# A change to a kernel

A Trainium2 kernel in raw Bass. Each change is traced through the code before it is run; then its result is given, and at the end why.

## The inputs

From the reference program:

~~~python
kernel_name = 'mk_prb_d1_jaxref_r8_7f5ccd'
~~~

The reference program's inputs, by name, type and shape:

~~~text
L0_attn_hidden_states: float32 [2, 1024, 512]
L0_attn_W_in: float32 [2048, 512]
L0_attn_conv_w: float32 [1024, 4]
L0_attn_conv_b: float32 [1024]
L0_attn_Wx: float32 [64, 1024]
L0_attn_dt_ln_w: float32 [32]
L0_attn_b_ln_w: float32 [16]
L0_attn_c_ln_w: float32 [16]
L0_attn_Wdt: float32 [1024, 32]
L0_attn_dt_bias: float32 [1024]
L0_attn_A: float32 [1024, 16]
L0_attn_D_param: float32 [1024]
L0_attn_W_out: float32 [512, 1024]
L0_ffn_W_gate: float16 [1792, 512]
L0_ffn_W_up: float16 [1792, 512]
L0_ffn_W_down: float16 [512, 1792]
~~~

## The kernel

This version passes the check below. Parts that the changes do not touch are left out, as marked.

~~~python
from contextlib import ExitStack
import concourse.bass as bass
from concourse import mybir
F32 = mybir.dt.float32
F32R = mybir.dt.float32r
F16 = mybir.dt.float16
ALU = mybir.AluOpType
ACT = mybir.ActivationFunctionType
AX = mybir.AxisListType
P = 128
BATCH, SEQ, H = 2, 1024, 512
D, N, TAPS, R = 1024, 16, 4, 32
M = 1792
T = 512
HALVES = SEQ // T
CHUNKS = BATCH * HALVES
TT = T // P
HT = H // P
DT = D // P
MT = M // P
G = 2
Q = DT // G
ST = T // G
SB = ST // P
LN_EPS, RMS_EPS = 1e-5, 1e-6
SSM = R + 2 * N
UP = T + TAPS - 1
DTR = 3 * R
JOBS = (
    {0: [("GT", 0, 0, 3)], 1: [("YT", i, i, i) for i in range(4)], 2: [("WO", 0, 0, 3)], 3: [("WO", 1, 0, 3)],
     4: [("WO", 2, 0, 3)], 5: [("WO", 3, 0, 3)], 6: [("GT", 1, 0, 3)], 7: [("Z", i, i, i) for i in range(4)],
     **{8 + i: [("GT", 2 + i, 0, 3)] for i in range(6)},
     14: [("UD", i, i, i) for i in range(4)], 15: [("XT", i, i, i) for i in range(4)]},
    {0: [("UT", 0, 0, 3)], **{1 + j: [("UT", 1 + j, 0, 2), ("YT", j, 3, 3)] for j in range(4)},
     **{5 + j: [("UT", 5 + j, 0, 2), ("UD", j, 3, 3)] for j in range(3)}, 8: [("WO", 0, 0, 3)], 9: [("WO", 1, 0, 3)],
     10: [("SSM", 0, 0, 3)], 11: [("UD", 3, 0, 0), ("DTT", 0, 3, 3)], 12: [("Z", i, i, i) for i in range(4)],
     13: [("WO", 2, 0, 2)], 14: [("WO", 3, 0, 2)]},
)
ORDER = tuple([(kind, i) for n in range(N) for kind, i, _, _ in jobs.get(n, [])] for jobs in JOBS)
STEP_OF = tuple({(kind, i): n for n in range(N) for kind, i, _, _ in jobs.get(n, [])} for jobs in JOBS)
QUARTER_OF = tuple({(kind, i): n * Q + q for n in range(N) for kind, i, q, _ in jobs.get(n, [])} for jobs in JOBS)
SOFT_STEP = (8, 13)
NORM_STEP = 9
def build(nc, x, w_in, conv_w, conv_b, w_x, dt_ln, b_ln, c_ln, w_dt, dt_bias, a_mat, d_par, w_out, w_gu, w_dn,
          b_rows, wdn_rows, out):
    with ExitStack() as ctx:
        def sb(name, shape, dt=F32):
            return ctx.enter_context(nc.sbuf_tensor(name, shape, dt))
        def bank(name):
            return ctx.enter_context(nc.psum_tensor(name, [P, 512], F32))
        def sem(name):
            return ctx.enter_context(nc.semaphore(name))
# ... lines 53 to 68 left out
        acc = sb("acc", [P, TT, H])
# ... lines 70 to 76 left out
        delta = sb("delta", [P, G, Q, T])
        du = sb("du", [P, G, Q, T])
# ... lines 79 to 108 left out
        HALF = MT // 2 * H
        wdn_stage = [z[:].rearrange("p g q t -> p (g q t)")[:, 0:HALF] for z in (delta, du)]
        pA = [bank(f"pA{i}") for i in range(2)]
        pT = [bank(f"pT{i}") for i in range(2)]
        pG = bank("pG")
        pO = [bank(f"pO{i}") for i in range(SB)]
        pX = bank("pX")
        s_const, s_wdn16, s_x = sem("consts_in"), sem("wdn16_in"), sem("x_in")
        s_win, s_gu, s_wd, s_brow = ([sem(f"{n}{i}") for i in range(2)] for n in ("win_in", "gu_in", "wdn_in", "brow_in"))
        s_wo, s_brows, s_out, s_stored = sem("wout_in"), sem("b_rows_stored"), sem("out_stored"), sem("wdn_stored")
        s_zeroed, s_ident, s_half, s_wdn, s_passed = (sem(n) for n in (
            "zeroed", "ident_done", "half_done", "wdn_rounded", "passed"))
        s_full, s_read = sem("side_bank_full"), sem("side_bank_read")
# ... lines 122 to 128 left out
        s_relu, s_soft, s_delta, s_du, s_ud = (sem(n) for n in ("z_relu", "soft", "delta", "du", "u_d"))
        s_b, s_keep, s_exp, s_scan, s_hT, s_stt = (sem(n) for n in (
            "b_done", "state_kept", "exp_done", "scan_done", "h_turned", "y_added"))
        s_up, s_tanh, s_v, s_hf, s_hhi, s_hlo, s_down, s_ffn = (sem(n) for n in (
            "up_done", "tanh_done", "v_done", "hf_done", "hhi_done", "hlo_done", "down_done", "ffn_added"))
        RING, ONE, BROW0 = 2, 1, 4
        N_SIDE = (len(ORDER[0]), len(ORDER[1]))
        def job(c, g, kind, i):
            return (c + 1) * sum(N_SIDE) + (N_SIDE[0] if g else 0) + ORDER[g].index((kind, i))
        def filled(k):
            return k + 1
        def emptied(k):
            return k + 1 + ONE
        def of_phase(ph, n, q=0, count=1):
            return ph * (N * count) + n * count + q + 1
        def unit(ph, n):
            return ph * MT + n + 1
        def silu(c, g, j):
            return (c + g) * (2 * DT) + (0 if g else DT) + j
        def phases(eng, phase):
            phase(-1, 0, False, False, False, True)
            phase(-1, 1, False, False, True, False)
            phase(0, 0, True, False, True, True)
            with eng.Fori(0, CHUNKS - 2) as c:
                phase(c, 1, True, True, True, False)
                phase(c + 1, 0, True, True, True, True)
            phase(CHUNKS - 2, 1, True, True, True, False)
            phase(CHUNKS - 1, 0, True, True, True, False)
            phase(CHUNKS - 1, 1, True, True, False, False)
            phase(CHUNKS, 0, False, True, False, False)
        def does(kind, post, work, ahead):
            return post if kind in ("YT", "WO") else ahead if kind == "XT" else work
        def ended(g, n, q, post, work, ahead):
            return [(kind, i) for m in range(N) for kind, i, _, last in JOBS[g].get(m, [])
                    if m * Q + last + 1 == n * Q + q and does(kind, post, work, ahead)]
        def scan_before(c, g):
            return not (isinstance(c, int) and c * G + g < 1)
        def plain(eng):
            eng.sem_inc(s_passed, 1)
# ... lines 168 to 173 left out
        def _(sp):
# ... lines 175 to 180 left out
            def load_win(c, g, j):
                k = silu(c, g, j)
                part = 0 if g else 1
                if not (isinstance(k, int) and k < 2):
                    before = (c, g, j - 2) if j >= 2 else (c, 0, j + DT - 2) if g else (c - 1, 1, j + DT - 2)
                    kind = "UT" if before[1] else "GT"
                    sp.wait_ge(s_full, filled(job(*before[:2], kind, before[2])))
                sp.dma_start(win[:, j % 2], w_in[j, part]).then_inc(s_win[j % 2], 16)
            def load_brow(c, g, n):
                ph = c * G + g
                sp.wait_ge(s_b, of_phase(ph, n - 2, 1, 2) + BROW0)
                sp.dma_start(brow[:, n % 2], b_rows[c, n].partition_broadcast(P)).then_inc(s_brow[n % 2], 16)
            def load_up(ph, n):
                sp.wait_ge(s_up, unit(ph, n - 2) + RING)
                sp.dma_start(wgu[:, n % 2], w_gu[n]).then_inc(s_gu[n % 2], 16)
            def load_down(ph, n):
                sp.wait_ge(s_down, unit(ph, n - 2) + RING)
                sp.dma_start(wdn[:, n % 2].bitcast(F32), wdn_rows[n]).then_inc(s_wd[n % 2], 16)
            def phase(c, g, scan, post, work, ahead):
                ph = c * G + g
                tiles = {STEP_OF[g][("UT" if g else "GT", j)]: j for j in range(DT)} if work else {}
                for n in range(-1, N):
                    if n == -1 and scan:
                        load_up(ph, 0)
                    if n == -1 and scan and ahead:
                        sp.wait_ge(s_xn, (c + 1) * TT)
                        plain(sp)
                        sp.dma_start(xin[:], x[c + 1]).then_inc(s_x, 16)
                    if n == -1 and post:
                        if not (isinstance(c, int) and (c, g) == (0, 1)):
                            sp.wait_ge(s_full, filled(job(c, 0, "WO", Q - 1) if g else job(c - 1, 1, "WO", Q - 1)))
                        first = 0 if g else Q
                        sp.dma_start(wout[:], w_out[:, first:first + Q]).then_inc(s_wo, 16)
                    if scan and n + 1 < N and n >= 0:
                        load_brow(c, g, n + 1)
                    if scan and 0 <= n and n + 1 < MT:
                        load_up(ph, n + 1)
                    if n >= 0 and n + 1 in tiles:
                        load_win(c, g, tiles[n + 1])
                    if scan and 0 <= n - 1 < MT:
                        if n == 1 and isinstance(ph, int) and ph == 0:
                            sp.wait_ge(s_stored, 32)
                        load_down(ph, n - 1)
                    if n == 4 and isinstance(c, int) and (c, g) == (-1, 1):
                        sp.wait_ge(s_wdn, 2)
                        for i in range(2):
                            sp.dma_start(wdn_rows[i * (MT // 2):(i + 1) * (MT // 2)].rearrange("m p h -> p m h"),
                                         wdn_stage[i].rearrange("p (m h) -> p m h", h=H)).then_inc(s_stored, 16)
                    if n == STEP_OF[1][("DTT", 0)] + 1 and g == 1 and work:
                        sp.wait_ge(s_read, emptied(job(c, 1, "DTT", 0)))
                        sp.dma_start(b_rows[c + 1], bT[DTR:DTR + N]).then_inc(s_brows, 16)
                    if n == N - 1 and work:
                        if g == 1:
                            sp.wait_ge(s_brows, (c + 2) * 16)
                            plain(sp)
                        load_brow(*((c + 1, 0) if g else (c, 1)), 0)
                    if n == N - 1 and g == 0 and ahead and not (isinstance(c, int) and c < 0):
                        load_win(c, 1, 0)
                    if n == N - 1 and g == 1 and work:
                        load_win(c + 1, 0, 0)
                    if post and g == 0 and n == STEP_OF[0][("WO", Q - 1)] + 2:
                        sp.wait_ge(s_read, emptied(job(c, 0, "WO", Q - 1)))
                        sp.dma_start(out[c - 1], acc[:]).then_inc(s_out, 16)
                    if scan and g == 0 and n == STEP_OF[0][("WO", Q - 1)] + 4:
                        sp.wait_ge(s_out, (c + 1) * 16)
                        plain(sp)
                        sp.dma_start(acc[:], x[c]).then_inc(s_acc, 16)
                plain(sp)
            phases(sp, phase)
            sp.wait_ge(s_out, (CHUNKS + 1) * 16)
        @block.gpsimd
        def _(pool):
            pool.sem_inc(s_b, BROW0)
            pool.sem_inc(s_keep, RING)
            pool.sem_inc(s_silu, RING)
            pool.sem_inc(s_hlo, RING)
            pool.memset(ident[:], 0.0).then_inc(s_zeroed, 1)
            pool.memset(state[:], 0.0).then_inc(s_zeroed, 1)
# ... lines 259 to 263 left out
            pool.wait_ge(s_half, 1)
            def make_b(c, g, n, half):
                ph = c * G + g
                if half == 0:
                    pool.wait_ge(s_brow[n % 2], (ph * (N // 2) + n // 2 + 1) * 16)
                qs = slice(half * (Q // 2), (half + 1) * (Q // 2))
                pool.tensor_tensor(b[:, n % 2, qs], du[:, g, qs], brow[:, n % 2].unsqueeze(1).broadcast_to([P, Q // 2, T]),
                                   ALU.mult).then_inc(s_b, 1)
            def keep_state(ph, g, n):
                pool.wait_ge(s_scan, of_phase(ph, n, Q - 1, Q) + RING)
                plain(pool)
                pool.tensor_copy(state[:, 1, g * Q:(g + 1) * Q, n:n + 1], h[:, n % 2, :, T - 1:T]).then_inc(s_keep, 1)
            def phase(c, g, scan, post, work, ahead):
                ph = c * G + g
                cc = c + 1
                def between(n):
                    if g == 1 and work:
                        j = n - STEP_OF[1][("UT", 0)]
                        if 0 < j <= DT:
                            pool.wait_ge(s_head, cc * DT + j)
                            pool.wait_ge(s_upad, cc * DT + j)
                            plain(pool)
                            pool.tensor_copy(carry[:, 1, j - 1], upad[:, (j - 1) % 2, T:UP]).then_inc(s_tail, 1)
                        if 0 <= j < DT:
                            if j == 0:
                                pool.wait_ge(s_full, filled(job(c, 0, "XT", HT - 1)))
                            if j >= 2:
                                pool.wait_ge(s_conv, (cc * DT + j - 1) * (TAPS - 1))
                            plain(pool)
                            pool.tensor_copy(upad[:, j % 2, 0:TAPS - 1], carry[:, cc % 2, j]).then_inc(s_head, 1)
                        if n == STEP_OF[1][("SSM", 0)] + 1:
                            pool.wait_ge(s_mse, (cc + 1) * 2)
                            pool.tensor_tensor(rms[:].rearrange("p t k -> p (t k)"),
                                               mse[:].rearrange("p t k -> p (t k)"), minus_half[:],
                                               ALU.pow).then_inc(s_rms, 1)
                        if 0 <= j - 2 < DT:
                            k = silu(c, 1, j - 2)
                            pool.wait_ge(s_sig, k + 1)
                            pool.tensor_tensor(u[:, j - 2], conv[:, (j - 2) % 3], sig[:, (j - 2) % 2], ALU.mult).then_inc(s_silu, 1)
                    if g == 0 and work:
                        for j in range(DT):
                            if STEP_OF[0][("GT", j)] == n - 2:
                                k = silu(c, 0, j)
                                pool.wait_ge(s_sig, k + 1)
                                pool.tensor_tensor(gate[:, j], gate[:, j], sig[:, j % 2], ALU.mult).then_inc(s_silu, 1)
                if scan_before(c, g):
                    keep_state(ph - 1, 1 - g, N - 1)
                for n in range(N):
                    if ahead and n == NORM_STEP:
                        pool.wait_ge(s_veps, cc + 1)
                        pool.tensor_tensor(rstd[:], veps[:], minus_half[:, 0:TT], ALU.pow).then_inc(s_rstd, 1)
                    if scan and n >= 1:
                        keep_state(ph, g, n - 1)
                    for half in range(2):
                        if half == 1:
                            between(n)
                        if n + 1 < N and scan:
                            make_b(c, g, n + 1, half)
                        if n + 1 == N and work:
                            if half == 0:
                                pool.wait_ge(s_du, (ph + 2) * 2)
                            make_b(*((c + 1, 0) if g else (c, 1)), 0, half)
                    if scan and 1 <= n <= MT:
                        pool.wait_ge(s_hhi, unit(ph, n - 1))
                        pool.wait_ge(s_down, unit(ph, n - 3) + RING)
                        pool.tensor_tensor(hlo[:, (n - 1) % 2], hf[:, (n - 1) % 2], hhi[:, (n - 1) % 2].bitcast(F32),
                                           ALU.subtract).then_inc(s_hlo, 1)
                plain(pool)
            phases(pool, phase)
        @block.scalar
        def _(act):
            def phase(c, g, scan, post, work, ahead):
                ph = c * G + g
                cc = c + 1
                nph, ng = ph + 1, 1 - g
                def empty(kind, i):
                    k = job(c, g, kind, i)
                    act.wait_ge(s_full, filled(k))
                    if kind == "XT":
                        act.copy(xnT[:, i], pX[:]).then_inc(s_read, 1)
                    elif kind == "UT":
                        if i >= 2:
                            act.wait_ge(s_tail, cc * DT + i - 1)
                            act.wait_ge(s_conv, (cc * DT + i - 1) * (TAPS - 1))
                        if i >= 3:
                            act.wait_ge(s_silu, silu(c, 1, i - 3) + 1 + RING)
                        act.copy(upad[:, i % 2, TAPS - 1:UP], pX[:]).then_inc(s_read, 1)
                        act.wait_ge(s_read, emptied(k))
                        act.activation(conv[:, i % 3], upad[:, i % 2, TAPS - 1:UP], ACT.Identity, bias=cb[:, i:i + 1],
                                       scale=cw[:, i, TAPS - 1:TAPS]).then_inc(s_upad, 1)
                    elif kind == "GT":
                        act.copy(gate[:, i], pX[:]).then_inc(s_read, 1)
                    elif kind == "SSM":
                        act.copy(shared[:, 0:TT * SSM], pX[:, 0:TT * SSM]).then_inc(s_ss, 1)
                        act.activation(shared[:, TT * SSM:2 * TT * SSM], pX[:, 0:TT * SSM],
                                       ACT.Square).then_inc(s_read, 1)
                    elif kind == "DTT":
                        act.copy(dtT[:], pX[0:DTR, :])
                        act.copy(bT[DTR:DTR + N], pX[DTR:DTR + N, :]).then_inc(s_read, 1)
                    elif kind == "Z":
                        act.activation(du[:, ng, i], pX[:], ACT.Relu,
                                       bias=dtb[:, ng * Q + i:ng * Q + i + 1]).then_inc(s_relu, 1)
                        act.activation(delta[:, ng, i], pX[:], ACT.Abs,
                                       bias=dtb[:, ng * Q + i:ng * Q + i + 1]).then_inc(s_read, 1)
                    elif kind == "UD":
                        act.copy(yT[:, ng, :, i * P:(i + 1) * P],
                                 pX[:].rearrange("p (t d) -> p t d", d=P)).then_inc(s_read, 1)
                def decay(p, pg, n, q):
                    act.wait_ge(s_scan, of_phase(p, n, q - 2, Q) + RING)
                    j = pg * Q + q
                    act.activation(pA[q % 2][:], delta[:, pg, q], ACT.Exp, scale=amat[:, j, n:n + 1]).then_inc(s_exp, 1)
                def scale_u(i):
                    j = ng * Q + i
                    act.wait_ge(s_silu, (silu(c, 1, j) if g else silu(c - 1, 1, j)) + 1 + RING)
                    if i >= 2:
                        act.wait_ge(s_full, filled(job(c, g, "UD", i - 2)))
                    act.activation(ud[:, i % 2], u[:, j], ACT.Copy, scale=dpar[:, j:j + 1]).then_inc(s_ud, 1)
                for n in range(N):
# ... lines 382 to 385 left out
                    for q in range(Q):
# ... lines 387 to 389 left out
                        if i is not None and q == 1:
                            act.wait_ge(s_silu, silu(c, 0, i) - 2 + 1 + RING)
                            act.wait_ge(s_read, emptied(job(c, 0, "GT", i)))
                            act.activation(sig[:, i % 2], gate[:, i], ACT.Tanh, scale=0.5).then_inc(s_tanh_side, 1)
                        if i is not None and q == 2:
                            act.wait_ge(s_tanh_side, silu(c, 0, i) + 1)
                            act.activation(sig[:, i % 2], sig[:, i % 2], ACT.Copy, scale=0.5, bias=0.5).then_inc(s_sig, 1)
                        if work and (n, q) == (N - 1, Q - 1):
                            act.wait_ge(s_delta, (nph + 1) * 2)
                            decay(nph, ng, 0, 0)
                        if scan and q == 3 and n < MT:
                            act.wait_ge(s_up, unit(ph, n) + RING)
                            act.activation(th[:], pG[:, 0:ST], ACT.Tanh, scale=0.5).then_inc(s_tanh, 1)
                        for kind, i in ended(g, n, q, post, work, ahead):
                            if kind not in ("YT", "WO"):
                                empty(kind, i)
                        if scan and q == 1 and 1 <= n <= MT:
                            act.wait_ge(s_hf, unit(ph, n - 1) + ONE)
                            act.wait_ge(s_down, unit(ph, n - 3) + RING)
                            act.copy(hhi[:, (n - 1) % 2], hf[:, (n - 1) % 2]).then_inc(s_hhi, 1)
                        if ahead and n == NORM_STEP + 1:
                            act.wait_ge(s_nmr, cc + 1)
                            act.activation(xn[:, q], xin[:, q], ACT.Identity, bias=nmr[:, q:q + 1],
                                           scale=rstd[:, q:q + 1]).then_inc(s_xn, 1)
                        if g == 1 and work and q < 2:
                            j = n - 2 - STEP_OF[1][("UT", 0)]
                            k = silu(c, 1, j)
                            if 0 <= j < DT and q == 0:
                                act.wait_ge(s_conv, (cc * DT + j + 1) * (TAPS - 1))
                                act.wait_ge(s_silu, k - 2 + 1 + RING)
                                act.activation(sig[:, j % 2], conv[:, j % 3], ACT.Tanh, scale=0.5).then_inc(s_tanh_side, 1)
                            if 0 <= j < DT and q == 1:
                                act.wait_ge(s_tanh_side, k + 1)
                                act.activation(sig[:, j % 2], sig[:, j % 2], ACT.Copy, scale=0.5, bias=0.5).then_inc(s_sig, 1)
                        if work and (n, q) == (SOFT_STEP[g], 0):
                            act.wait_ge(s_read, emptied(job(c, g, "Z", Q - 1)))
                            act.activation(delta[:, ng], delta[:, ng], ACT.Exp, scale=-1.0).then_inc(s_soft, 1)
                        if work and (n, q) == (SOFT_STEP[g], 2):
                            act.wait_ge(s_soft, nph * 2 + 1)
                            act.activation(delta[:, ng], delta[:, ng], ACT.Ln, bias=1.0).then_inc(s_soft, 1)
                        if g == 1 and work and n == N - 2 and q == 3:
                            if scan:
                                act.wait_ge(s_up, unit(ph, MT - 1) + RING)
                            act.copy(xhi[:], xnT[:]).then_inc(s_xhi, 1)
                        for i in range(Q):
                            if work and n * Q + q + 2 == QUARTER_OF[g][("UD", i)]:
                                scale_u(i)
                for kind, i in ended(g, N, 0, post, work, ahead):
                    empty(kind, i)
                plain(act)
            phases(act, phase)
        @block.vector
        def _(dve):
            for s, start in ((s_scan, RING), (s_stt, RING), (s_hf, ONE), (s_ffn, ONE), (s_read, ONE)):
                dve.sem_inc(s, start)
            def prepare():
                dve.wait_ge(s_const, 16 * len(consts))
                dve.tensor_copy(wdt_rounded[2 * R:DTR].bitcast(F32R), wdt_raw[2 * R:DTR]).then_inc(s_wdt, 1)
                dve.tensor_copy(wdt[0:2 * R], wdt_raw[0:2 * R]).then_inc(s_wdt, 1)
                dve.wait_ge(s_wdt, 2)
                dve.tensor_tensor(wdt[2 * R:DTR], wdt_raw[2 * R:DTR], wdt_rounded[2 * R:DTR], ALU.subtract).then_inc(s_wdt, 1)
                dve.wait_ge(s_wdn16, 16)
                for i in range(2):
                    dve.tensor_copy(wdn_stage[i], wdn16[:, i * HALF:(i + 1) * HALF]).then_inc(s_wdn, 1)
            def phase(c, g, scan, post, work, ahead):
                ph = c * G + g
                cc = c + 1
                nph, ng = ph + 1, 1 - g
                def add_y(p, pg, n, t):
                    dve.wait_ge(s_hT, of_phase(p, n, t, TT))
                    dve.scalar_tensor_tensor(yT[:, pg, t], pT[t % 2][:], cn[:, t, n:n + 1], yT[:, pg, t],
                                             ALU.mult, ALU.add).then_inc(s_stt, 1)
                def empty(kind, i):
                    k = job(c, g, kind, i)
                    if kind == "YT":
                        j = ng * Q + i
                        dve.wait_ge(s_full, filled(k))
                        dve.wait_ge(s_silu, (silu(c, 0, j) if g else silu(c - 1, 0, j)) + 1 + RING)
                        dve.tensor_tensor(gate[:, j], pX[:], gate[:, j], ALU.mult).then_inc(s_read, 1)
                    elif kind == "WO":
                        dve.wait_ge(s_full, filled(k))
                        if i == 0:
                            dve.wait_ge(s_ffn, ph * SB + ONE)
                        dve.tensor_tensor(acc[:, i], acc[:, i], pX[:], ALU.add).then_inc(s_read, 1)
                def rms_sums():
                    parts = [(0, R), (R, R + N), (R + N, SSM)]
                    dve.wait_ge(s_ss, cc + 1)
                    dve.wait_ge(s_read, emptied(job(c, g, "SSM", 0)))
                    for i, (lo, hi) in enumerate(parts):
                        dve.tensor_reduce(ms[:, :, i:i + 1], sq[:, :, lo:hi], AX.X, ALU.add).then_inc(s_ms, 1)
                    dve.tensor_tensor(sw[:], ss[:], lnw[:].unsqueeze(1).broadcast_to([P, TT, SSM]),
                                      ALU.mult).then_inc(s_sw, 1)
                    dve.wait_ge(s_ms, (cc + 1) * 3)
                    dve.tensor_scalar(mse[:, :, 0:1], ms[:, :, 0:1], 1.0 / R, RMS_EPS, ALU.mult, ALU.add).then_inc(s_mse, 1)
                    dve.tensor_scalar(mse[:, :, 1:3], ms[:, :, 1:3], 1.0 / N, RMS_EPS, ALU.mult, ALU.add).then_inc(s_mse, 1)
                def rms_norms():
                    parts = [(0, R), (R, R + N), (R + N, SSM)]
                    dve.wait_ge(s_rms, cc + 1)
                    dve.wait_ge(s_sw, cc + 1)
                    for i, (lo, hi) in enumerate(parts):
                        to = dts[:, :, DTR:DTR + N] if i == 1 else ssn[:, :, lo:hi]
                        dve.tensor_tensor(to, sw[:, :, lo:hi],
                                          rms[:, :, i:i + 1].broadcast_to([P, TT, hi - lo]), ALU.mult).then_inc(s_ssn, 1)
                    dve.wait_ge(s_ssn, cc * 3 + 1)
                    dve.tensor_copy(dts[:, :, 0:R].bitcast(F32R), ssn[:, :, 0:R]).then_inc(s_dts, 1)
# ... lines 495 to 499 left out
                for n in range(N):
                    if ahead and n == NORM_STEP:
# ... lines 502 to 508 left out
                        dve.wait_ge(s_mv, (cc + 1) * TT)
                        dve.tensor_scalar(veps[:], meanvar[:, :, 1], LN_EPS, None, ALU.add).then_inc(s_veps, 1)
                    for q in range(Q):
                        if scan:
                            if q == 0:
                                dve.wait_ge(s_keep, of_phase(ph, n - 2) + RING)
                            if q % 2 == 0:
                                dve.wait_ge(s_b, of_phase(ph, n, q // 2, 2) + BROW0)
                            dve.wait_ge(s_exp, of_phase(ph, n, q, Q))
                            j = g * Q + q
                            dve.tensor_tensor_scan(h[:, n % 2, q], pA[q % 2][:], b[:, n % 2, q],
                                                   state[:, c % HALVES, j, n:n + 1], ALU.mult, ALU.add).then_inc(s_scan, 1)
                        if scan and 1 <= n <= MT and q == 0:
                            dve.wait_ge(s_tanh, unit(ph, n - 1))
                            dve.scalar_tensor_tensor(v[:], th[:], 1.0, pG[:, ST:2 * ST], ALU.add, ALU.mult).then_inc(s_v, 1)
                        if n == 0 and scan_before(c, g):
                            add_y(ph - 1, 1 - g, N - 1, q)
                        if n >= 1 and scan:
                            if n == 1 and q == 0:
                                dve.wait_ge(s_cn, c + 1)
                                dve.wait_ge(s_read, emptied(job(c - 1, 1, "UD", Q - 1) if g == 0 else job(c, 0, "UD", Q - 1)))
                            add_y(ph, g, n - 1, q)
                        if scan and 1 <= n <= MT and q == 0:
                            dve.wait_ge(s_v, unit(ph, n - 1))
                            dve.wait_ge(s_hlo, unit(ph, n - 3) + RING)
                            dve.scalar_tensor_tensor(hf[:, (n - 1) % 2], pG[:, 0:ST], 0.5, v[:],
                                                     ALU.mult, ALU.mult).then_inc(s_hf, 1)
                        for kind, i in ended(g, n, q, post, work, ahead):
                            empty(kind, i)
                        if ahead and n == NORM_STEP and q == 3:
                            dve.wait_ge(s_rstd, cc + 1)
                            dve.scalar_tensor_tensor(nmr[:], meanvar[:, :, 0], -1.0, rstd[:], ALU.mult, ALU.mult).then_inc(s_nmr, 1)
                        if g == 1 and work:
                            j = n - 1 - STEP_OF[1][("UT", 0)]
                            if 0 <= j < DT and q >= 1:
                                if q == 1:
# ... lines 545 to 548 left out
                                dve.scalar_tensor_tensor(conv[:, j % 3], upad[:, j % 2, q - 1:q - 1 + T], cw[:, j, q - 1:q],
                                                         conv[:, j % 3], ALU.mult, ALU.add).then_inc(s_conv, 1)
                            if n == STEP_OF[1][("SSM", 0)] + 1 and q == 1:
                                rms_sums()
# ... lines 553 to 557 left out
                        if work and g == 0 and 0 <= n - SOFT_STEP[0] - 2 < 4 and q == 2:
                            i = n - SOFT_STEP[0] - 2
                            qs = slice(i % 2 * (Q // 2), (i % 2 + 1) * (Q // 2))
                            if i < 2:
                                dve.wait_ge(s_soft, nph * 2 + 2)
                                dve.tensor_tensor(delta[:, 1, qs], delta[:, 1, qs], du[:, 1, qs], ALU.add).then_inc(s_delta, 1)
                            else:
                                dve.wait_ge(s_delta, nph * 2 + i - 1)
                                dve.tensor_tensor(du[:, 1, qs], delta[:, 1, qs], u[:, Q + i % 2 * (Q // 2):Q + (i % 2 + 1) * (Q // 2)],
                                                  ALU.mult).then_inc(s_du, 1)
                        if work and g == 1 and (n, q) == (SOFT_STEP[1] + 1, 0):
                            dve.wait_ge(s_soft, nph * 2 + 2)
                            dve.tensor_tensor(delta[:, ng], delta[:, ng], du[:, ng], ALU.add).then_inc(s_delta, 2)
                        if work and g == 1 and (n, q) == (SOFT_STEP[1] + 1, 1):
                            dve.wait_ge(s_delta, (nph + 1) * 2)
                            dve.tensor_tensor(du[:, ng], delta[:, ng], u[:, ng * Q:(ng + 1) * Q], ALU.mult).then_inc(s_du, 2)
                    if scan and g == 0 and n == 0:
                        dve.wait_ge(s_stt, of_phase(ph - 1, N - 1, TT - 1, TT) + RING)
                        dve.wait_ge(s_ssn, (c + 1) * 3)
                        plain(dve)
                        dve.tensor_copy(cn[:], ssn[:, :, R + N:SSM]).then_inc(s_cn, 1)
                if scan:
                    dve.wait_ge(s_down, unit(ph, MT - 1) + RING)
                    dve.wait_ge(s_acc, (c + 1) * 16)
                    if g == 1:
                        dve.wait_ge(s_read, emptied(job(c, 1, "WO", Q - 1)))
                    for t in range(SB):
                        dve.tensor_tensor(acc[:, g * SB + t], acc[:, g * SB + t], pO[t][:], ALU.add).then_inc(s_ffn, 1)
                plain(dve)
            phases(dve, phase)
        @block.tensor
        def _(pe):
# ... lines 590 to 592 left out
            def phase(c, g, scan, post, work, ahead):
# ... lines 594 to 596 left out
                def turn_h(p, n, t):
                    if t == 0:
                        pe.wait_ge(s_scan, of_phase(p, n, Q - 1, Q) + RING)
                    pe.wait_ge(s_stt, of_phase(p, n, t - 2, TT) + RING)
                    for q in range(Q):
                        last = pe.transpose(pT[t % 2][:, q * P:(q + 1) * P], h[:, n % 2, q, t * P:(t + 1) * P], ident[:])
                    last.then_inc(s_hT, 1)
                def up(n, part):
                    if part == 0:
                        pe.wait_ge(s_gu[n % 2], (ph * (MT // 2) + n // 2 + 1) * 16)
                        pe.wait_ge(s_hf, unit(ph, n - 1) + ONE)
                    for k in range(HT):
                        for xx in (xhi, xlo):
                            last = pe.matmul(pG[:, part * ST:(part + 1) * ST], wgu[:, n % 2, part, k],
                                             xx[:, k, g * ST:(g + 1) * ST], start=(k == 0 and xx is xhi),
                                             stop=(k == HT - 1 and xx is xlo))
                    if part == 1:
                        last.then_inc(s_up, 1)
                def down(n):
                    if n == 0:
                        pe.wait_ge(s_ffn, ph * SB + ONE)
                    pe.wait_ge(s_wd[n % 2], (ph * (MT // 2) + n // 2 + 1) * 16)
                    pe.wait_ge(s_hlo, unit(ph, n) + RING)
                    for t in range(SB):
                        for hh in (hhi, hlo):
                            last = pe.matmul(pO[t][:], hh[:, n % 2, t * P:(t + 1) * P], wdn[:, n % 2],
                                             start=(n == 0 and hh is hhi), stop=(n == MT - 1 and hh is hlo))
                    last.then_inc(s_down, 1)
                def side(kind, i, k, part, parts):
                    first, last = part == 0, None
                    if kind in ("UT", "GT"):
                        if first:
                            pe.wait_ge(s_win[i % 2], (silu(c, g, i) // 2 + 1) * 16)
                        for m in range(HT * part // parts, HT * (part + 1) // parts):
                            last = pe.matmul(pX[:], win[:, i % 2, m], xnT[:, m], start=(m == 0), stop=(m == HT - 1))
                    elif kind == "WO":
                        if first and i == 0:
                            pe.wait_ge(s_wo, ph * 16)
                        for m in range(Q * part // parts, Q * (part + 1) // parts):
                            last = pe.matmul(pX[:], gate[:, ng * Q + m, i * P:(i + 1) * P], wout[:, m],
                                             start=(m == 0), stop=(m == Q - 1))
                    elif kind == "SSM":
                        if first:
                            pe.wait_ge(s_silu, silu(c, 1, DT - 1) + 1 + RING)
                        for t in range(TT * part // parts, TT * (part + 1) // parts):
                            for m in range(DT):
                                last = pe.matmul(pX[:, t * SSM:(t + 1) * SSM], u[:, m, t * P:(t + 1) * P], wx[:, m],
                                                 start=(m == 0), stop=(m == DT - 1))
                    elif kind == "Z":
                        j = ng * Q + i
                        last = pe.matmul(pX[:], wdt[:, j * P:(j + 1) * P], dtT[:],
                                         start=True, stop=True)
                    else:
                        if kind == "XT" and i == 0:
                            pe.wait_ge(s_xn, (cc + 1) * TT)
                        if kind == "YT" and i == 0:
                            pe.wait_ge(s_stt, of_phase(ph - 1, N - 1, TT - 1, TT) + RING)
                        if kind == "UD":
                            pe.wait_ge(s_ud, (ph + 1) * Q + i + 1)
                        if kind == "DTT":
                            pe.wait_ge(s_ssn, (cc + 1) * 3)
                            pe.wait_ge(s_dts, (cc + 1) * 3)
                        plain(pe)
                        for t in range(TT):
                            ts = slice(t * P, (t + 1) * P)
                            if kind == "XT":
                                last = pe.transpose(pX[:, ts], xn[:, t, i * P:(i + 1) * P], ident[:])
                            elif kind == "YT":
                                last = pe.transpose(pX[:, ts], yT[:, ng, t, i * P:(i + 1) * P], ident[:])
                            elif kind == "UD":
                                last = pe.transpose(pX[:, ts], ud[:, i % 2, ts], ident[:])
                            elif kind == "DTT":
                                last = pe.transpose(pX[0:DTR + N, ts], dts[:, t], ident[:])
                    if part == parts - 1:
                        last.then_inc(s_full, 1)
                if isinstance(c, int) and (c, g) == (-1, 1):
                    pe.wait_ge(s_const, 16 * len(consts))
                    pe.wait_ge(s_wdt, 3)
                for n in range(N):
                    for q in range(Q):
                        if n == 0 and scan_before(c, g) and q < 3:
                            turn_h(ph - 1, N - 1, q + 1)
                        if n >= 1 and scan and q < 3:
                            turn_h(ph, n - 1, q + 1)
                        if scan and q == 3:
# ... lines 682 to 686 left out
                                pe.wait_ge(s_xlo, c + 1)
                            if 1 <= q <= 2 and n < MT:
                                up(n, q - 1)
                        for kind, i, q0, q1 in JOBS[g].get(n, []):
                            if q0 <= q <= q1:
                                k = job(c, g, kind, i)
                                if q == q0:
                                    pe.wait_ge(s_read, emptied(k - 1))
                                if does(kind, post, work, ahead):
                                    side(kind, i, k, q - q0, q1 - q0 + 1)
                                elif q == q1:
                                    pe.sem_inc(s_full, 1)
                                    pe.sem_inc(s_read, 1)
                plain(pe)
            phases(pe, phase)
def kernel(**inputs):
    import numpy as np
    import concourse.bacc as bacc
    from concourse.bass_utils import run_bass_kernel_spmd as run
    a = {k.replace("L0_", ""): np.asarray(v) for k, v in inputs.items()}
    def tiles(w, n):
        return w.reshape(n, P, -1).transpose(1, 0, 2)
    w_in = a["attn_W_in"].reshape(2, DT, P, HT, P).transpose(1, 0, 4, 3, 2)
    w_gu = np.stack([a["ffn_W_gate"], a["ffn_W_up"]]).reshape(2, MT, P, HT, P).transpose(1, 4, 0, 3, 2)
    arrays = {
        "x": a["attn_hidden_states"].reshape(CHUNKS, TT, P, H).transpose(0, 2, 1, 3),
        "w_in": w_in,
        "conv_w": tiles(a["attn_conv_w"], DT),
        "conv_b": a["attn_conv_b"].reshape(DT, P).T,
        "w_x": tiles(a["attn_Wx"].T, DT),
        "dt_ln": a["attn_dt_ln_w"], "b_ln": a["attn_b_ln_w"], "c_ln": a["attn_c_ln_w"],
        "w_dt": a["attn_Wdt"].T,
        "dt_bias": a["attn_dt_bias"].reshape(DT, P).T,
        "a_mat": tiles(a["attn_A"], DT),
        "d_par": a["attn_D_param"].reshape(DT, P).T,
        "w_out": tiles(a["attn_W_out"].T, DT),
        "w_gu": w_gu,
        "w_dn": tiles(a["ffn_W_down"].T, MT).reshape(P, MT * H),
    }
    arrays = {k: np.ascontiguousarray(v) for k, v in arrays.items()}
    nc = bacc.Bacc("TRN2", target_bir_lowering=False, num_devices=1)
    aps = {k: nc.dram_tensor(k, v.shape, mybir.dt.from_np(v.dtype), kind="ExternalInput").ap()
           for k, v in arrays.items()}
    aps["b_rows"] = nc.dram_tensor("b_rows", (CHUNKS, N, T), F32, kind="Internal").ap()
    aps["wdn_rows"] = nc.dram_tensor("wdn_rows", (MT, P, H), F32, kind="Internal").ap()
    aps["out"] = nc.dram_tensor("out", (CHUNKS, P, TT, H), F32, kind="ExternalOutput").ap()
    build(nc, **aps)
    got = run(nc, [arrays], core_ids=[0]).results[0]["out"]
    return got.transpose(0, 2, 1, 3).reshape(BATCH, SEQ, H)
~~~

## The check

Each version is built for the chip and then run in the instruction-level simulator with its race detector on. The run must end, and the outputs must be finite and agree with the reference within bounds. A version can fail by a data race, a semaphore race, a deadlock, NaN or inf, wrong values, a read of memory that it has not written, or a refusal by the build. The simulator fills memory that was never written with NaN and refuses most reads of bytes that still belong to an earlier tile. The race detector takes semaphore waits and drains, with what follows from them, as order. Queue order serves between TensorE's matmuls and transposes, except in the row-tile case below; on another engine it does not order a compute instruction's write after an earlier compute instruction's read, whatever the distance. It also counts as data races, when nothing orders them, two engines on one PSUM bank and 32-partition quadrant, reads included; two matmuls from different row tiles of one tiling mode into one bank and quadrant; and two Pool instructions in which different Q7 cores both read or both write the same 16 partitions, the cores being counted from each operand's start partition. A wait on an engine's compute instruction covers its earlier compute instructions. Most reads of SBUF or PSUM bytes last written under another tensor's name are refused, padding included.

## Change 1, to the kernel above

~~~diff
--- before.py
+++ after.py
@@ -30,7 +30,8 @@
     {0: [("GT", 0, 0, 3)], 1: [("YT", i, i, i) for i in range(4)], 2: [("WO", 0, 0, 3)], 3: [("WO", 1, 0, 3)],
      4: [("WO", 2, 0, 3)], 5: [("WO", 3, 0, 3)], 6: [("GT", 1, 0, 3)], 7: [("Z", i, i, i) for i in range(4)],
      **{8 + i: [("GT", 2 + i, 0, 3)] for i in range(6)},
-     14: [("UD", i, i, i) for i in range(4)], 15: [("XT", i, i, i) for i in range(4)]},
+     **{14 + j: [(kind, 2 * j + i, 2 * i + m, 2 * i + m) for i in range(2) for m, kind in enumerate(("UD", "XT"))]
+        for j in range(2)}},
     {0: [("UT", 0, 0, 3)], **{1 + j: [("UT", 1 + j, 0, 2), ("YT", j, 3, 3)] for j in range(4)},
      **{5 + j: [("UT", 5 + j, 0, 2), ("UD", j, 3, 3)] for j in range(3)}, 8: [("WO", 0, 0, 3)], 9: [("WO", 1, 0, 3)],
      10: [("SSM", 0, 0, 3)], 11: [("UD", 3, 0, 0), ("DTT", 0, 3, 3)], 12: [("Z", i, i, i) for i in range(4)],
@@ -139,6 +140,10 @@
             return k + 1
         def emptied(k):
             return k + 1 + ONE
+        def alone(c):
+            return isinstance(c, int) and (c < 0 or c == CHUNKS)
+        def bank_of(c, k):
+            return (pX, pT[0])[k % 2] if alone(c) else pX
         def of_phase(ph, n, q=0, count=1):
             return ph * (N * count) + n * count + q + 1
         def unit(ph, n):
@@ -156,6 +161,9 @@
             phase(CHUNKS - 1, 0, True, True, True, False)
             phase(CHUNKS - 1, 1, True, True, False, False)
             phase(CHUNKS, 0, False, True, False, False)
+        def missing(g, n, q, post, work, ahead):
+            return [(kind, i) for m in range(N) for kind, i, _, last in JOBS[g].get(m, [])
+                    if m * Q + last + 1 == n * Q + q and not does(kind, post, work, ahead)]
         def does(kind, post, work, ahead):
             return post if kind in ("YT", "WO") else ahead if kind == "XT" else work
         def ended(g, n, q, post, work, ahead):
@@ -238,7 +246,11 @@
                         load_win(c, 1, 0)
                     if n == N - 1 and g == 1 and work:
                         load_win(c + 1, 0, 0)
-                    if post and g == 0 and n == STEP_OF[0][("WO", Q - 1)] + 2:
+                    if alone(c) and c == CHUNKS and n - 1 in range(2, 6):
+                        t = n - 3
+                        sp.wait_ge(s_read, emptied(job(c, 0, "WO", t)))
+                        sp.dma_start(out[c - 1][:, t], acc[:, t]).then_inc(s_out, 16)
+                    if post and g == 0 and not alone(c) and n == STEP_OF[0][("WO", Q - 1)] + 2:
                         sp.wait_ge(s_read, emptied(job(c, 0, "WO", Q - 1)))
                         sp.dma_start(out[c - 1], acc[:]).then_inc(s_out, 16)
                     if scan and g == 0 and n == STEP_OF[0][("WO", Q - 1)] + 4:
@@ -247,7 +259,7 @@
                         sp.dma_start(acc[:], x[c]).then_inc(s_acc, 16)
                 plain(sp)
             phases(sp, phase)
-            sp.wait_ge(s_out, (CHUNKS + 1) * 16)
+            sp.wait_ge(s_out, (CHUNKS + TT) * 16)
         @block.gpsimd
         def _(pool):
             pool.sem_inc(s_b, BROW0)
@@ -320,8 +332,7 @@
                         if n + 1 < N and scan:
                             make_b(c, g, n + 1, half)
                         if n + 1 == N and work:
-                            if half == 0:
-                                pool.wait_ge(s_du, (ph + 2) * 2)
+                            pool.wait_ge(s_du, (ph + 1) * 2 + half + 1)
                             make_b(*((c + 1, 0) if g else (c, 1)), 0, half)
                     if scan and 1 <= n <= MT:
                         pool.wait_ge(s_hhi, unit(ph, n - 1))
@@ -338,6 +349,7 @@
                 nph, ng = ph + 1, 1 - g
                 def empty(kind, i):
                     k = job(c, g, kind, i)
+                    pX = bank_of(c, k)
                     act.wait_ge(s_full, filled(k))
                     if kind == "XT":
                         act.copy(xnT[:, i], pX[:]).then_inc(s_read, 1)
@@ -368,6 +380,10 @@
                     elif kind == "UD":
                         act.copy(yT[:, ng, :, i * P:(i + 1) * P],
                                  pX[:].rearrange("p (t d) -> p t d", d=P)).then_inc(s_read, 1)
+                def skip(n, q):
+                    for kind, i in missing(g, n, q, post, work, ahead):
+                        act.wait_ge(s_full, filled(job(c, g, kind, i)))
+                        act.sem_inc(s_read, 1)
                 def decay(p, pg, n, q):
                     act.wait_ge(s_scan, of_phase(p, n, q - 2, Q) + RING)
                     j = pg * Q + q
@@ -400,6 +416,8 @@
                         if scan and q == 3 and n < MT:
                             act.wait_ge(s_up, unit(ph, n) + RING)
                             act.activation(th[:], pG[:, 0:ST], ACT.Tanh, scale=0.5).then_inc(s_tanh, 1)
+                        if isinstance(c, int) and c < 0:
+                            skip(n, q)
                         for kind, i in ended(g, n, q, post, work, ahead):
                             if kind not in ("YT", "WO"):
                                 empty(kind, i)
@@ -434,6 +452,8 @@
                         for i in range(Q):
                             if work and n * Q + q + 2 == QUARTER_OF[g][("UD", i)]:
                                 scale_u(i)
+                if isinstance(c, int) and c < 0:
+                    skip(N, 0)
                 for kind, i in ended(g, N, 0, post, work, ahead):
                     empty(kind, i)
                 plain(act)
@@ -461,6 +481,7 @@
                                              ALU.mult, ALU.add).then_inc(s_stt, 1)
                 def empty(kind, i):
                     k = job(c, g, kind, i)
+                    pX = bank_of(c, k)
                     if kind == "YT":
                         j = ng * Q + i
                         dve.wait_ge(s_full, filled(k))
@@ -533,6 +554,10 @@
                             dve.wait_ge(s_hlo, unit(ph, n - 3) + RING)
                             dve.scalar_tensor_tensor(hf[:, (n - 1) % 2], pG[:, 0:ST], 0.5, v[:],
                                                      ALU.mult, ALU.mult).then_inc(s_hf, 1)
+                        if isinstance(c, int) and c == CHUNKS:
+                            for kind, i in missing(g, n, q, post, work, ahead):
+                                dve.wait_ge(s_full, filled(job(c, g, kind, i)))
+                                dve.sem_inc(s_read, 1)
                         for kind, i in ended(g, n, q, post, work, ahead):
                             empty(kind, i)
                         if ahead and n == NORM_STEP and q == 3:
@@ -565,12 +590,12 @@
                                 dve.wait_ge(s_delta, nph * 2 + i - 1)
                                 dve.tensor_tensor(du[:, 1, qs], delta[:, 1, qs], u[:, Q + i % 2 * (Q // 2):Q + (i % 2 + 1) * (Q // 2)],
                                                   ALU.mult).then_inc(s_du, 1)
-                        if work and g == 1 and (n, q) == (SOFT_STEP[1] + 1, 0):
+                        if work and g == 1 and n == SOFT_STEP[1] + 1 and q < 2:
+                            qs = slice(q * (Q // 2), (q + 1) * (Q // 2))
                             dve.wait_ge(s_soft, nph * 2 + 2)
-                            dve.tensor_tensor(delta[:, ng], delta[:, ng], du[:, ng], ALU.add).then_inc(s_delta, 2)
-                        if work and g == 1 and (n, q) == (SOFT_STEP[1] + 1, 1):
-                            dve.wait_ge(s_delta, (nph + 1) * 2)
-                            dve.tensor_tensor(du[:, ng], delta[:, ng], u[:, ng * Q:(ng + 1) * Q], ALU.mult).then_inc(s_du, 2)
+                            dve.tensor_tensor(delta[:, 0, qs], delta[:, 0, qs], du[:, 0, qs], ALU.add).then_inc(s_delta, 1)
+                            dve.wait_ge(s_delta, nph * 2 + q + 1)
+                            dve.tensor_tensor(du[:, 0, qs], delta[:, 0, qs], u[:, qs], ALU.mult).then_inc(s_du, 1)
                     if scan and g == 0 and n == 0:
                         dve.wait_ge(s_stt, of_phase(ph - 1, N - 1, TT - 1, TT) + RING)
                         dve.wait_ge(s_ssn, (c + 1) * 3)
@@ -624,6 +649,7 @@
                     last.then_inc(s_down, 1)
                 def side(kind, i, k, part, parts):
                     first, last = part == 0, None
+                    pX = bank_of(c, k)
                     if kind in ("UT", "GT"):
                         if first:
                             pe.wait_ge(s_win[i % 2], (silu(c, g, i) // 2 + 1) * 16)
@@ -672,6 +698,8 @@
                 if isinstance(c, int) and (c, g) == (-1, 1):
                     pe.wait_ge(s_const, 16 * len(consts))
                     pe.wait_ge(s_wdt, 3)
+                if isinstance(c, int) and (c, g) == (0, 0):
+                    pe.wait_ge(s_read, emptied(job(0, 0, "GT", 0) - 1))
                 for n in range(N):
                     for q in range(Q):
                         if n == 0 and scan_before(c, g) and q < 3:
@@ -690,13 +718,16 @@
                         for kind, i, q0, q1 in JOBS[g].get(n, []):
                             if q0 <= q <= q1:
                                 k = job(c, g, kind, i)
-                                if q == q0:
+                                if q == q0 and not alone(c):
                                     pe.wait_ge(s_read, emptied(k - 1))
+                                if q == q0 and alone(c) and k >= 2:
+                                    pe.wait_ge(s_read, emptied(k - 2))
                                 if does(kind, post, work, ahead):
                                     side(kind, i, k, q - q0, q1 - q0 + 1)
                                 elif q == q1:
                                     pe.sem_inc(s_full, 1)
-                                    pe.sem_inc(s_read, 1)
+                                    if not alone(c):
+                                        pe.sem_inc(s_read, 1)
                 plain(pe)
             phases(pe, phase)
 def kernel(**inputs):
~~~

### Trace

**Step 1. The hunks, in order.**
- `JOBS[0]`: steps 14 and 15 become UD0, XT0, UD1, XT1 and UD2, XT2, UD3, XT3, one per quarter.
- `alone(c)` and `bank_of(c, k)`: for c = -1 and c = CHUNKS, odd jobs use `pT[0]` and even ones `pX`.
- `missing`: lists the jobs that a phase does not do.
- SP: the last chunk is stored in four pieces, and the final `s_out` count changes.
- Pool: `s_du` is waited per half.
- ACT: `bank_of` in `empty`, and `skip` raises `s_read` for missing jobs when c < 0.
- DVE: `bank_of`, and missing jobs at c = CHUNKS raise `s_read`. For g = 1, delta and du are computed in halves.
- PE: `bank_of`, one wait at phase (0,0), a wait on `emptied(k - 2)` instead of `emptied(k - 1)` in alone phases, and no `s_read` increment there.

**Step 2. Job numbers.** `N_SIDE[0]` = 1+4+4+1+4+6+4+4 = 28. `N_SIDE[1]` = 8 UT + 4 YT + 4 UD + 4 WO + SSM + DTT + 4 Z = 26. The sum is 54. Phase (-1,0) has k = 0..27, (-1,1) has 28..53, (0,0) starts at 54, and (4,0) starts at 270. `emptied(k-2)` = k. XT3 is still job 27, so Pool's wait on `filled(job(c, 0, "XT", HT - 1))` still covers every job of the phase.

**Step 3. UD and XT interleaved in ordinary phases.** Does `ud[:, i % 2]` survive? `scale_u(2)` runs at quarter 58 and waits for `filled` of UD0 (quarter 56). The two slots hold. XT overwrites `xnT` only after GT7 at step 13, and `up` reads `xhi` and `xlo`. This closes.

**Step 4. Stores.** For c = 4, n = 3..6 gives t = 0..3. WO t runs at step 2+t and is emptied at quarter 0 of step 3+t. SP waits `emptied(job(c, 0, "WO", t))`. Formerly there were CHUNKS stores, against a final constant of CHUNKS+1. The per-chunk wait `(c + 1) * 16` asks for 16 already at c = 0, so one starting unit lies in left-out lines. The new total is 1 + 3 + TT = CHUNKS + TT. The count agrees.

**Step 5. Delta and du halves.** At nph = 0, q = 0: the add raises `s_delta` to 1, the wait is for 1, and the multiply raises `s_du` to 1. At q = 1 both reach 2. Pool's half 0 waits for (ph+1)*2+1 = 1 and half 1 for 2. In g = 0 the steps i = 2 and 3 likewise write halves 0 and 1, one increment each. Slices are [P, 2, T] on all operands. ACT's `decay` waits for (nph+1)*2. This holds.

**Step 6. `pT[0]` as a side bank.** At (4,0), is `turn_h` for the preceding phase still using it? Job 271 is YT0, the first odd one, and it waits `s_stt` up to the last `add_y`. At (0,0) the added wait is for `emptied(53)`, so every use at c = -1 is over before `turn_h` starts. The bank reuse itself is guarded: job k waits for the reader of k-2. No bank conflict is found.

**Step 7. What did the removed wait on k-1 protect besides the bank?** `emptied(k - 1)` also told PE that the reader of job k-1 had written its SBUF result. Jobs that consume the preceding job's result must be checked.

Phase (-1,1), first job: UT0, k = 28. Its waits are `s_read` >= 28, which is `emptied(26)` (UD3, a skipped job), and `s_win[0]`. It reads `xnT[:, m]` for m = 0..3. `xnT[:, 3]` is written by ACT in `empty("XT", 3)`, job 27, whose `s_read` increment makes 29. The part for m = 3 is issued at q = 3 of the same job with no new `s_read` wait. `s_win` counts a load that does not depend on XT3. The once-only PE waits are `s_const` and `s_wdt`, which have no tie to job 27. Nothing printed orders ACT's write of `xnT[:, 3]` before PE's read.

**Step 8. DTT to Z0 in the same phase.** At step 11, DTT runs at q = 3, and at step 12, q = 0, comes Z0. Indices in `ORDER[1]`: UT0 0; UT1/YT0 to UT4/YT3 1..8; UT5/UD0 to UT7/UD2 9..14; WO0 15; WO1 16; SSM 17; UD3 18; DTT 19; Z0 20. So DTT is k = 47 and Z0 is k = 48. Z0 waits `s_read` >= 48, which is `emptied(46)`, UD3. The Z branch of `side` has no wait of its own. Z0's matmul reads `dtT[:]`, which `act.copy(dtT[:], pX[0:DTR, :])` writes only after `s_full` reaches 48. PE's queue puts Z0 directly behind the DTT transposes, so the matmul can read `dtT` before its first write. In the old code `emptied(47)` closed exactly this.

**Step 9. YT to WO in the last phase.** YT3 is 274, WO0 is 275, and WO0 waits `emptied(273)`, which is YT2. Its part 3 reads `gate[:, ng*Q+3]`, multiplied in place by DVE in job 274. `s_wo` counts a DMA. There is no scan, so no other PE wait lies between. The same kind of hole is open here.

**Step 10. Are semaphores themselves clean?** `s_read` has a single incrementing compute engine in each alone phase, save DVE's starting ONE. PE no longer waits for `emptied(-1)` = 1. ACT may count jobs 0 and 1 before DVE's ONE, so PE's wait for 2 at job 2 can be met by different increments. Also, XT0's `last.then_inc(s_full, 1)` is followed by UD1's bare `pe.sem_inc(s_full, 1)`. The Trainium skill's PSUM page says that a sequencer-only increment waits for dispatch, not completion. Both are semaphore suspicions. Whether the detector counts them depends on how it models bare increments and the starting ones.

**Step 11. Progress.** PE waits for smaller counts than before, and ACT or DVE supplies the `s_read` increments that PE dropped, except for the last job of (4,0), job 297, which no later wait needs. No cycle appears.

**Step 12. Forecast.** The strongest fault is the lost producer order: `xnT[:, 3]` at UT0, then `dtT` at Z0, later `gate` at WO0. All are reads by PE unordered with a write by ACT or DVE, whatever the schedule. UT0's three earlier matmul groups may let ACT's copy land in time, but there is still no order, so a data race should be reported first. An unwritten read of `dtT` or a semaphore race is the rival report.

Verdict before the run: it fails with a data race (chance of passing: 4 in 100).

### Result

The version failed with a semaphore race.

~~~text
SemaphoreRace: PE (I-9447) waits for semaphore $121 side_bank_read >= 2, which can be met by DVE (I-5105) (incremented it to 1), Activation (I-2590) (incremented it to 2) and also by Activation (I-2590) (incremented it to 2), Activation (I-2592) (incremented it to 3): on hardware the wait may pass after either.
~~~

## Trying a fix

Step 10 found this: PE's wait for `side_bank_read` >= 2 at job 2 can pass on DVE's starting ONE plus ACT's I-2590, or on ACT's I-2590 and I-2592. Step 10's bare `s_full` increments and the producer gaps of steps 7, 8 and 9 need mending too.

~~~diff
--- before.py
+++ after.py
@@ -719,8 +719,8 @@
                             if q0 <= q <= q1:
                                 k = job(c, g, kind, i)
-                                if q == q0 and not alone(c):
-                                    pe.wait_ge(s_read, emptied(k - 1))
-                                if q == q0 and alone(c) and k >= 2:
-                                    pe.wait_ge(s_read, emptied(k - 2))
+                                if q == q0:
+                                    near = (not alone(c) or not does(kind, post, work, ahead)
+                                            or (kind in ("UT", "Z", "WO") and i == 0))
+                                    pe.wait_ge(s_read, emptied(k - 1 if near else k - 2))
                                 if does(kind, post, work, ahead):
                                     side(kind, i, k, q - q0, q1 - q0 + 1)
~~~

Job 0 now waits for DVE's ONE before it raises `s_full`, so ACT's increments follow it. Every skipped job waits for the previous reader, which orders bare increments on PE, ACT and DVE after completed work. UT0, Z0 and WO0 wait for `xnT`, `dtT` and `gate`. These waits existed before the change, so no cycle is expected. The risk is a fault in left-out lines, or a detector stricter about the remaining `k - 2` waits. Chance of passing: 83 in 100.

The patched version passed the check.

The run bears out the wait at job 0. It shows no fault at UT0, Z0, WO0 or the bare increments, but tested none of those waits alone, and the patched version was not run on a chip. The patch cures the fault. It orders a little more than needed: UT0 and WO0 read the last `xnT` and `gate` blocks only in part 3, so their first three parts give up overlapping the previous job's reader.

## Why change 1 failed

An increment that a wait for at least a count did not count is safe when it is ordered after the wait, or after the increments that the wait counted. At job 2 PE's wait for 2 can count DVE's ONE and ACT's I-2590, and I-2592 is then ordered after neither the wait nor ONE. The kernel before the change had PE wait for `emptied(-1)` = 1 at job 0, so DVE's ONE was seen before PE raised `s_full`. For this wait a chip would likely take no harm: if ONE is late the count is only lower, and ACT has then finished both jobs, which were skipped. That follows from the code and is not run.

The trace in hindsight. Step 12 went wrong. Step 10 had the fault with the right number, but left it hanging on how the detector models bare and starting increments, although the check names a semaphore race as a failure and two unordered engines can each help to meet this wait. Following `phases` would also have put it first: job 2 of `phase(-1, 0, ...)` comes before UT0 in `phase(-1, 1, ...)`.

The recounts in steps 7 to 9 hold: UT0 waits for 28 while XT3's reader makes 29, Z0 waits for 48 while DTT's reader makes 49, and WO0 waits for `emptied(273)`. The missing orders are visible in the code, but the run did not report them. The patched version closes them, since these three jobs wait for `emptied(k - 1)` again.

Step 6 was too sure that "The bank reuse itself is guarded". In phase `(-1, 0)` ACT's bare increment for UD1 (job 22) follows its copy of XT0 (job 21) with no wait for that copy. It can bring `s_read` to 23 first, which is all that XT1 (job 23) waits for before it writes the same `pT[0]`. In the patched version PE waits for `emptied(21)` before it raises `s_full` for job 22, so ACT's bare increment comes after the copy. The run of change 1 did not report this either.

The bare `s_full` increment of step 10 is likewise not in the report. The same wait at each skipped job closes it: the previous job's reader can have finished only after that job's own `s_full` increment.

To carry over. When increments of a counting semaphore move to another engine and early waits on it are dropped, check for each remaining wait that every increment it does not count is ordered after the wait or after all the increments it counts, the starting one included. Then check which data reads the dropped waits also protected.
